# A change to a kernel

A Trainium2 kernel in Tile for eight cores. Each change is traced through the code before it is run; then its result is given, and at the end why.

## The inputs

From the reference program:

~~~python
kernel_name = 'mk_recurrent_d1_jaxref_r8_b316b1'
~~~

The reference program's inputs, by name, type and shape, before any split over the cores:

~~~text
L0_attn_u: bfloat16 [4, 256, 256]
L0_attn_W_in: bfloat16 [1156, 256]
L0_attn_W_conv: bfloat16 [640, 1, 4]
L0_attn_b_conv: bfloat16 [640]
L0_attn_dt_bias: bfloat16 [4]
L0_attn_A_log: bfloat16 [4]
L0_attn_D: bfloat16 [4]
L0_attn_norm_w: bfloat16 [512]
L0_attn_W_out: bfloat16 [256, 512]
L0_ffn_wg: bfloat16 [256, 8]
L0_ffn_fc1_w: bfloat16 [8, 256, 1024]
L0_ffn_fc1_b: bfloat16 [8, 1024]
L0_ffn_fc2_w: bfloat16 [8, 1024, 256]
L0_ffn_fc2_b: bfloat16 [8, 256]
~~~

## The kernel

This version passes the check below.

~~~python
import concourse.bass as bass
import concourse.tile as tile
from concourse import mybir
from concourse.libnrt import PhysicalAddress, get_dma_mask_from_physical, logical_to_physical_core_id
BF = mybir.dt.bfloat16
F32 = mybir.dt.float32
ACT = mybir.ActivationFunctionType
ALU = mybir.AluOpType
AX = mybir.AxisListType
ET = mybir.EngineType
GROUPS = [list(range(8))]
COLS = ((0, 128), (128, 256))
def input_shard_spec():
    e8 = ("core_a", "core_b", "hbm")
    return {
        "L0_ffn_fc1_w": (e8, None, None),
        "L0_ffn_fc1_b": (e8, None),
        "L0_ffn_fc2_w": (e8, None, None),
        "L0_ffn_fc2_b": (e8, None),
        "L0_attn_dt_bias": ("hbm",),
        "L0_attn_A_log": ("hbm",),
        "L0_attn_D": ("hbm",),
        "L0_attn_norm_w": ("hbm",),
        "L0_attn_W_out": (None, "hbm"),
    }
def route(arm, r):
    chip = arm.logical - arm.logical % 8
    here = logical_to_physical_core_id(arm.logical, arm.node_id_4, trn_type="TRN2")
    there = logical_to_physical_core_id(chip + r, arm.node_id_4, trn_type="TRN2")
    pa = PhysicalAddress.from_phys(there, node_id=arm.node_id_4)
    return dict(pid=pa.pnc, routing_id=pa.rid, dma_engine_mask=get_dma_mask_from_physical(here, there))
def lanes(arm, src, dst):
    chip = arm.logical - arm.logical % 8
    a, b = (logical_to_physical_core_id(chip + r, arm.node_id_4, trn_type="TRN2") for r in (src, dst))
    return get_dma_mask_from_physical(a, b).bit_count()
def kernel(tc, ins, outs):
    nc = tc.nc
    u = ins["L0_attn_u"][:].flatten_outer_dims()
    w_in, w_conv, b_conv = ins["L0_attn_W_in"], ins["L0_attn_W_conv"], ins["L0_attn_b_conv"]
    out = outs[0]
    V, S, G, T = nc.vector, nc.scalar, nc.gpsimd, nc.tensor
    with tc.sbuf_pool(name="sb", bufs=1) as sb, tc.psum_pool(name="ps", bufs=1) as ps:
        def pst(tag, name, shape=(128, 512), dtype=F32):
            return ps.tile(list(shape), dtype, name=name, tag=tag, bufs={"t": 2, "l": 1, "g": 2, "m": 3}[tag])
        def sbt(name, shape, dtype=BF):
            return sb.tile(list(shape), dtype, name=name)
        xa = sbt("xa", [128, 8, 260])
        x = xa[:, :, 0:256]
        xo = sbt("xo", [128, 256])
        wg = sbt("wg", [128, 2, 8])
        winx = sbt("winx", [128, 3, 256])
        winz = sbt("winz", [128, 2, 256])
        wdt = sbt("wdt", [2, 256])
        wcv = sbt("wcv", [128, 5, 4])
        fc1 = sbt("fc1", [128, 2, 1024])
        fc2 = sbt("fc2", [128, 8, 256])
        wout = sbt("wout", [128, 2, 256])
        nwr = sbt("nwr", [2, 128])
        dpar = sbt("dpar", [128, 2])
        alog = sbt("alog", [128, 2])
        dtb = sbt("dtb", [128, 2])
        b1 = sbt("b1", [128, 8])
        b2 = sbt("b2", [128, 256])
        bcv = sbt("bcv", [1, 640])
        ident = sbt("ident", [128, 128])
        ustr = sbt("ustr", [128, 128])
        n256 = sbt("n256", [128, 128])
        iota = sbt("iota", [128, 256])
        uif = sbt("uif", [128, 128])
        zero = sbt("zero", [128, 512])
        ones = sbt("ones", [128, 256])
        mean_w = sbt("mean_w", [128, 128])
        epst = sbt("epst", [128, 1], F32)
        onet = sbt("onet", [128, 1], F32)
        mhalf = sbt("mhalf", [128, 1], F32)
        c01 = sbt("c01", [128, 2], F32)
        mkp = sbt("mkp", [128, 17])
        xpre = sbt("xpre", [128, 3, 260])
        bcx = sbt("bcx", [128, 384])
        xr = u.rearrange("(n p) d -> p n d", p=128)
        sy = nc.sync.dma_start
        ysend = [sbt(f"ysend{q}", [128, 8, c1 - c0]) for q, (c0, c1) in enumerate(COLS)]
        yrecv = [sbt(f"yrecv{q}", [128, 8, c1 - c0]) for q, (c0, c1) in enumerate(COLS)]
        ssend = sbt("ssend", [128, 260])
        srecv = sbt("srecv", [128, 260])
        full = sbt("full", [128, 8, 256])
        def bc128(ap):
            return ap[:].unsqueeze(0).to_broadcast([128, 2])
        with tc.manual_schedule(engines={ET.SP}):
            for q in range(4):
                sy(out=x[:, 2 * q:2 * q + 2, :], in_=xr[:, 2 * q:2 * q + 2, :])
            pid = nc.sync.partition_id()
            par = pid % 2
            sy(out=wdt[:], in_=w_in[bass.ds(par * 2 + 1152, 2), :])
            sy(out=winx[:, 2, :], in_=w_in[1024:1152, :])
            sy(out=winx[:, 0:2, :], in_=w_in[bass.ds(par * 256 + 512, 256), :].rearrange("(t p) d -> p t d", p=128))
            sy(out=nwr[:], in_=ins["L0_attn_norm_w"][:].rearrange("(c p) -> c p", p=128))
            sy(out=winz[:], in_=w_in[bass.ds(par * 256, 256), :].rearrange("(t p) d -> p t d", p=128))
            sy(out=wcv[:], in_=w_conv[:, 0, :].rearrange("(t p) k -> p t k", p=128))
            sy(out=alog[:], in_=bc128(ins["L0_attn_A_log"]))
            sy(out=dtb[:], in_=bc128(ins["L0_attn_dt_bias"]))
            sy(out=fc1[:], in_=ins["L0_ffn_fc1_w"][0].rearrange("(k p) h -> p k h", p=128))
            sy(out=b1[:], in_=ins["L0_ffn_fc1_b"][0].rearrange("(p m) -> p m", m=8))
            sy(out=bcv[:], in_=b_conv[:].unsqueeze(0))
            sy(out=b2[:], in_=ins["L0_ffn_fc2_b"][0].unsqueeze(0).to_broadcast([128, 256]))
            sy(out=fc2[:], in_=ins["L0_ffn_fc2_w"][0].rearrange("(p m) d -> p m d", m=8))
            sy(out=dpar[:], in_=bc128(ins["L0_attn_D"]))
            sy(out=xo[:], in_=u[bass.ds(pid * 128, 128), :])
        ENG = {ET.PE, ET.Activation, ET.DVE, ET.Pool, ET.SP}
        with tc.manual_schedule(engines=ENG):
            S.preload_act_table_set("natural_log_exp_and_others")
            S.dma_start(out=wg[:], in_=ins["L0_ffn_wg"][:, :].rearrange("(k p) e -> p k e", p=128))
            apid = nc.scalar.partition_id()
            apar = apid % 2
            S.dma_start(out=wout[:], in_=ins["L0_attn_W_out"][:, :].rearrange("(t p) c -> p t c", p=128))
            V.memset(zero[:], 0.0)
            V.memset(mean_w[:], 1.0 / 256.0)
            V.memset(ones[:], 1.0)
            V.memset(epst[:], 1e-5)
            V.memset(onet[:], 1.0)
            V.memset(mhalf[:], -0.5)
            V.memset(c01[:, 0:1], 0.0)
            V.memset(c01[:, 1:2], 1.0)
            V.memset(mkp[:, 0:1], 0.0)
            V.memset(xpre[:, :, 0:4], 0.0)
            V.memset(bcx[:], 0.0)
            csb = sbt("csb", [128, 2, 128])
            neg = sbt("neg", [128, 128])
            wgs = sbt("wgs", [128, 2, 3, 10])
            V.memset(wgs[:, :, 0, 9:10], 1.0)
            V.memset(wgs[:, :, 1:3, 9:10], 0.0)
            vpid = nc.vector.partition_id()
            vb = vpid // 2
            ab = apid // 2
            ppid = nc.tensor.partition_id()
            pb = ppid // 2
            pp = ppid % 2
            def tri(out_, in_, step, cm, op, fill, n=128):
                G.affine_select(out=out_, in_=in_, pattern=[[step, n]], compare_op=op, fill=fill, base=0, channel_multiplier=cm)
            tri(ident[:], ones[:, 0:128], -1, 1, ALU.is_equal, 0.0)
            G.iota(iota[:], pattern=[[1, 256]], base=-256, channel_multiplier=0, allow_small_or_imprecise_dtypes=True)
            tri(ustr[:], ones[:, 0:128], 1, -1, ALU.is_gt, 0.0)
            G.tensor_scalar(out=n256[:], in0=ident[:], scalar1=-256.0, scalar2=None, op0=ALU.mult)
            tri(uif[:], ones[:, 0:128], 1, -1, ALU.is_ge, 0.0)
            t2 = sbt("t2", [128, 2])
            G.tensor_tensor(out=t2[:], in0=ident[:, 0:2], in1=ident[:, 2:4], op=ALU.add)
            G.tensor_tensor(out=t2[:], in0=t2[:], in1=ident[:, 4:6], op=ALU.add)
            sel = sbt("sel", [128, 2, 128])
            G.tensor_copy(out=sel[:], in_=t2[:].unsqueeze(2).to_broadcast([128, 2, 128]))
            selm = sbt("selm", [128, 2, 128])
            G.memset(neg[:], -1e30)
            G.memset(neg[0:6, :], 0.0)
            G.affine_select(out=neg[:], in_=neg[:], pattern=[[1, 128]], compare_op=ALU.is_gt, fill=0.0, base=6, channel_multiplier=-1)
            G.tensor_tensor(out=selm[:], in0=sel[:], in1=neg[:].unsqueeze(1).to_broadcast([128, 2, 128]), op=ALU.add)
            mc = sbt("mc", [128, 2, 6])
            G.memset(mc[:], -1e30)
            G.affine_select(out=mc[:], in_=mc[:], pattern=[[0, 2], [-1, 6]], compare_op=ALU.is_gt, fill=0.0, base=-122, channel_multiplier=1)
            G.tensor_copy(out=csb[:, :, 6:128], in_=ident[:, 0:122].unsqueeze(1).to_broadcast([128, 2, 122]))
            dz = pst("m", "dz")
            def dummy(n, w=512):
                for _ in range(n):
                    T.matmul(dz[:, 0:w], zero[:, 0:128], zero[:, 0:w], start=True, stop=True)
            dummy(2)
            st = sbt("st", [128, 8, 6], F32)
            xT = sbt("xT", [128, 2, 1024])
            lg_sb = sbt("lgs", [128, 8, 10], F32)
            def x_t(q, e):
                tp = pst("t" if q < 2 else "m", f"xtp{q}", (128, 2, 256), BF)
                for k in range(2):
                    for jj in range(2):
                        T.transpose(tp[:, k, jj * 128:(jj + 1) * 128], x[:, 2 * q + jj, k * 128:(k + 1) * 128], ident[:])
                if e is S:
                    S.copy(out=xT[:, :, q * 256:(q + 1) * 256], in_=tp[:])
                else:
                    V.tensor_copy(out=xT[:, :, q * 256:(q + 1) * 256], in_=tp[:])
            def stats(j):
                V.bn_stats(out=st[:, j, :], in_=x[:, j, :])
            x_t(0, S)
            wmp = pst("l", "wmp", (128, 8))
            for k in range(2):
                T.matmul(wmp[:], mean_w[:], wg[:, k, :], start=(k == 0), stop=(k == 1))
            r0 = sbt("r0", [128, 2, 8], F32)
            stats(0)
            stats(1)
            V.tensor_tensor(out=r0[:], in0=wg[:], in1=wmp[:].unsqueeze(1).to_broadcast([128, 2, 8]), op=ALU.subtract)
            V.tensor_copy(out=wgs[:, :, 0, 0:8], in_=r0[:])
            V.tensor_tensor(out=r0[:], in0=r0[:], in1=wgs[:, :, 0, 0:8], op=ALU.subtract)
            V.tensor_copy(out=wgs[:, :, 1, 0:8], in_=r0[:])
            V.tensor_tensor(out=wgs[:, :, 2, 0:8], in0=r0[:], in1=wgs[:, :, 1, 0:8], op=ALU.subtract)
            V.tensor_copy(out=wgs[:, :, :, 8:9], in_=wgs[:, :, :, bass.ds(vpid, 1)])
            x_t(1, S)
            x_t(2, S)
            stats(2)
            x_t(3, V)
            stats(3)
            dummy(1, 256)
            lg = pst("l", "lg", (128, 8, 30))
            def logits(q):
                for j in (2 * q, 2 * q + 1):
                    for k in range(2):
                        T.matmul(lg[:, j, :], xT[:, k, j * 128:(j + 1) * 128], wgs[:, k].rearrange("p t e -> p (t e)"),
                                 start=(k == 0), stop=(k == 1))
            winT = sbt("winT", [128, 2, 640])
            wdT = sbt("wdT", [128, 2, 2])
            wbp = pst("t", "wbp", (128, 2, 386), BF)
            for q in range(4):
                logits(q)
            for k in range(2):
                T.transpose(wbp[:, k, 384:386], wdt[:, k * 128:(k + 1) * 128], ident[0:2, 0:2])
            wdm = pst("m", "wdm", (128, 2))
            ss = sbt("ss", [128, 4], F32)
            sj = sbt("sj", [128, 256])
            def square(j):
                S.activation(out=sj[:], in_=x[:, j, :], func=ACT.Square, accum_out=ss[:, j - 4:j - 3])
            wdr = sbt("wdr", [128, 2, 2], F32)
            wds = sbt("wds", [128, 2, 2, 2])
            wdmS = sbt("wdmS", [128, 2], F32)
            wzo = pst("t", "wzo", (128, 4, 256), BF)
            for c in range(2):
                for t in range(2):
                    T.transpose(wzo[:, 2 + c, t * 128:(t + 1) * 128], wout[:, t, c * 128:(c + 1) * 128], ident[:])
            for k in range(2):
                T.transpose(wbp[:, k, 256:384], winx[:, 2, k * 128:(k + 1) * 128], ident[:])
            dummy(2)
            nw_p = pst("m", "nw_p", (128, 2), BF)
            T.transpose(nw_p[:], nwr[:], ident[0:2, 0:2])
            nwc = sbt("nwc", [128, 2], F32)
            dummy(1)
            square(4)
            square(5)
            for j in range(6, 8):
                square(j)
            S.copy(out=wdT[:], in_=wbp[:, :, 384:386])
            V.tensor_reduce(out=lg_sb[:], in_=lg[:].rearrange("p n (t e) -> p n e t", t=3), axis=AX.X, op=ALU.add)
            gt = sbt("gt", [128, 8, 8])
            V.tensor_tensor(out=gt[:], in0=lg_sb[:, :, 0:8], in1=lg_sb[:, :, 8:9].to_broadcast([128, 8, 8]), op=ALU.is_gt)
            smv = lg_sb[:, 4:8, 9:10]
            V.tensor_scalar(out=st[:, 4:8, 1:2], in0=smv, scalar1=1.0 / 256.0, scalar2=None, op0=ALU.mult)
            mu = sbt("mu", [128, 8, 1], F32)
            df = sbt("df", [128, 8, 1], F32)
            m2 = sbt("m2", [128, 8, 1], F32)
            rs = sbt("rs", [128, 8], F32)
            nmr = sbt("nmr", [128, 8], F32)
            lv = sbt("lv", [128, 8], F32)
            rank = sbt("rank", [128, 8], F32)
            V.tensor_reduce(out=rank[:], in_=gt[:], axis=AX.X, op=ALU.add)
            V.tensor_scalar(out=st[:, 4:8, 4:5], in0=smv, scalar1=1.0 / 256.0, scalar2=None, op0=ALU.mult)
            mk = mkp[:, 1:17]
            V.tensor_tensor(out=mk.rearrange("p (s n) -> p s n", s=2), in0=rank[:].unsqueeze(1).to_broadcast([128, 2, 8]),
                            in1=c01[:].unsqueeze(2).to_broadcast([128, 2, 8]), op=ALU.is_equal)
            V.tensor_tensor(out=df[:], in0=st[:, :, 1:2], in1=st[:, :, 4:5], op=ALU.subtract)
            sm2 = sbt("sm2", [128, 4], F32)
            V.scalar_tensor_tensor(out=sm2[:], in0=smv[:, :, 0], scalar=-1.0 / 256.0, in1=smv[:, :, 0], op0=ALU.mult, op1=ALU.mult)
            sc = sbt("sc", [128, 17])
            V.tensor_tensor_scan(out=sc[:], data0=ones[:, 0:17], data1=mkp[:], initial=0.0, op0=ALU.mult, op1=ALU.add)
            pos = pst("l", "pos", (128, 2, 8))
            T.matmul(pos[:], n256[:], mk, start=True, stop=False)
            T.matmul(pos[:], ustr[:], mk, start=False, stop=False)
            T.matmul(pos[:], ones[:, 0:128], sc[:, 0:16], start=False, stop=True)
            for k in range(2):
                T.matmul(wdm[:], mean_w[:], wdT[:, k, :], start=(k == 0), stop=(k == 1))
            S.copy(out=wdmS[:], in_=wdm[:])
            G.tensor_tensor(out=wdr[:], in0=wdT[:], in1=wdmS[:].unsqueeze(1).to_broadcast([128, 2, 2]), op=ALU.subtract)
            G.tensor_copy(out=wds[:, :, 0, :], in_=wdr[:])
            G.tensor_tensor(out=wds[:, :, 1, :], in0=wdr[:], in1=wds[:, :, 0, :], op=ALU.subtract)
            V.tensor_tensor(out=m2[:, 0:4], in0=st[:, 0:4, 2:3], in1=st[:, 0:4, 5:6], op=ALU.add)
            V.scalar_tensor_tensor(out=df[:], in0=df[:], scalar=64.0, in1=df[:], op0=ALU.mult, op1=ALU.mult)
            V.tensor_tensor(out=m2[:, 4:8, 0], in0=sm2[:], in1=ss[:], op=ALU.add)
            V.tensor_tensor(out=mu[:], in0=st[:, :, 1:2], in1=st[:, :, 4:5], op=ALU.add)
            V.tensor_tensor(out=m2[:], in0=m2[:], in1=df[:], op=ALU.add)
            posc = sbt("posc", [128, 8], F32)
            V.tensor_reduce(out=posc[:], in_=pos[:].rearrange("p s n -> p n s"), axis=AX.X, op=ALU.min)
            P = sbt("P", [128, 8, 256])
            def onehot(e, j):
                e.tensor_scalar(out=P[:, j, :], in0=iota[:], scalar1=posc[:, j:j + 1], scalar2=None, op0=ALU.is_equal)
            onehot(G, 7)
            onehot(V, 0)
            for k in range(2):
                for t in range(2):
                    T.transpose(wbp[:, k, t * 128:(t + 1) * 128], winx[:, t, k * 128:(k + 1) * 128], ident[:])
            for c in range(2):
                for t in range(2):
                    T.transpose(wzo[:, c, t * 128:(t + 1) * 128], winz[:, t, c * 128:(c + 1) * 128], ident[:])
            dt_p = pst("m", "dt_p", (128, 2, 4))
            wcx = sbt("wcx", [128, 3, 4])
            aexp = sbt("aexp", [128, 2], F32)
            S.activation(out=lv[:], in_=m2[:, :, 0], func=ACT.Ln, scale=1.0 / 256.0, bias=epst[:])
            S.copy(out=wcx[:, 2, :], in_=wcv[:, 4, :])
            S.activation(out=rs[:], in_=lv[:], func=ACT.Exp, scale=-0.5)
            S.activation(out=aexp[:], in_=alog[:], func=ACT.Exp)
            S.copy(out=xa[:, :, 256], in_=rs[:])
            S.copy(out=winT[:, :, 256:640], in_=wbp[:, :, 0:384])
            dps = [pst("g", f"dp{i}", (128, 260)) for i in range(2)]
            PT = sbt("PT", [128, 8, 2, 128])
            def disp(j, a, b):
                for i in range(2):
                    T.matmul(dps[i][:, a:b], P[:, j, i * 128:(i + 1) * 128], xa[:, j, a:b], start=(j == 0 and a == 0), stop=(j == 6))
            dv0, dv, da, de, du, dl, dd, dr, dq, dt = [sbt("sp%d" % i, [128, 4], F32) for i in range(10)]
            v22 = lambda t: t[:].rearrange("p (j h) -> p j h", j=2)
            m1 = sbt("m1", [128, 1], F32)
            qd = sbt("qd", [128, 8], F32)
            onehot(V, 1)
            onehot(V, 2)
            for j in range(3):
                disp(j, 0, 256)
            V.scalar_tensor_tensor(out=nmr[:], in0=mu[:, :, 0], scalar=-0.5, in1=rs[:], op0=ALU.mult, op1=ALU.mult)
            V.tensor_tensor(out=xa[:, :, 257], in0=rs[:], in1=xa[:, :, 256], op=ALU.subtract)
            V.tensor_copy(out=xa[:, :, 258], in_=nmr[:])
            V.tensor_scalar(out=nwc[:], in0=nw_p[:], scalar1=512.0 ** 0.5, scalar2=None, op0=ALU.mult)
            V.tensor_tensor(out=xa[:, :, 259], in0=nmr[:], in1=xa[:, :, 258], op=ALU.subtract)
            onehot(V, 3)
            onehot(V, 4)
            xnm = sbt("xnm", [128, 2, 256])
            for j in range(2):
                S.activation(out=xnm[:, j, :], in_=x[:, bass.ds(ab * 2 + j, 1), :].rearrange("p a f -> p (a f)"), func=ACT.Identity,
                             scale=rs[:, bass.ds(ab * 2 + j, 1)], bias=nmr[:, bass.ds(ab * 2 + j, 1)])
            onehot(V, 5)
            onehot(V, 6)
            for j in range(2):
                for k in range(2):
                    T.matmul(dt_p[:, j, :], xT[:, k, bass.ds(pb * 256 + j * 128, 128)], wds[:, k].rearrange("p t h -> p (t h)"),
                             start=(k == 0), stop=(k == 1))
            nc.sync.dma_start_transpose(out=PT[:].rearrange("p j c t -> p (j c) t"), in_=P[:].rearrange("p j s -> p (j s)"))
            for j in range(3):
                disp(j, 256, 260)
            for j in (3, 4, 7, 5, 6):
                disp(j, 0, 260)
            V.tensor_reduce(out=v22(dv0), in_=dt_p[:].rearrange("p j (t h) -> p j h t", t=2), axis=AX.X, op=ALU.add)
            V.tensor_reduce(out=m1[:], in_=lg_sb[:, bass.ds(vpid, 1), 0:8].rearrange("p a e -> p (a e)"), axis=AX.X, op=ALU.max)
            V.tensor_tensor(out=v22(dv), in0=v22(dv0), in1=rs[:, bass.ds(vb * 2, 2)].unsqueeze(2).to_broadcast([128, 2, 2]), op=ALU.mult)
            V.tensor_tensor(out=v22(dv), in0=v22(dv), in1=dtb[:].unsqueeze(1).to_broadcast([128, 2, 2]), op=ALU.add)
            V.tensor_scalar(out=qd[:], in0=lg_sb[:, bass.ds(vpid, 1), 0:8].rearrange("p a e -> p (a e)"), scalar1=m1[:], scalar2=rs[:, bass.ds(vpid, 1)], op0=ALU.subtract, op1=ALU.mult)
            V.scalar_tensor_tensor(out=da[:], in0=dv[:], scalar=-1.0, in1=dv[:], op0=ALU.mult, op1=ALU.min)
            woT = sbt("woT", [128, 2, 256])
            def wo_scale(c):
                V.tensor_scalar(out=woT[:, c, :], in0=wzo[:, 2 + c, :], scalar1=nwc[:, c:c + 1], scalar2=None, op0=ALU.mult)
            S.copy(out=wcx[:, 0:2, :], in_=wcv[:, bass.ds(apar * 2, 2), :])
            S.activation(out=de[:], in_=da[:], func=ACT.Exp)
            sl = sbt("sl", [128, 4], F32)
            ex = sbt("ex", [128, 8], F32)
            z8 = sbt("z8", [128, 1], F32)
            dn = sbt("dn", [128, 2, 256])
            S.activation(out=ex[:], in_=qd[:], func=ACT.Exp, accum_out=z8[:])
            V.tensor_reduce(out=sl[:, 0:2], in_=dps[0][:, 256:260].rearrange("p (a t) -> p a t", t=2), axis=AX.X, op=ALU.add)
            V.tensor_scalar(out=du[:], in0=de[:], scalar1=1.0, scalar2=None, op0=ALU.add)
            V.tensor_reduce(out=sl[:, 2:4], in_=dps[1][:, 256:260].rearrange("p (a t) -> p a t", t=2), axis=AX.X, op=ALU.add)
            V.tensor_scalar(out=dn[:, 0, :], in0=dps[0][:, 0:256], scalar1=sl[:, 0:1], scalar2=sl[:, 1:2], op0=ALU.mult, op1=ALU.add)
            S.activation(out=dl[:], in_=du[:], func=ACT.Ln)
            S.activation(out=dn[:, 1, :], in_=dps[1][:, 0:256], func=ACT.Identity, scale=sl[:, 2:3], bias=sl[:, 3:4])
            S.preload_act_table_set("gelu_apprx_tanh_and_others")
            mtp = pst("m", "mtp", (128, 2, 2, 128), BF)
            zs = sbt("zs", [128, 2, 256])
            zt = sbt("zt", [128, 2, 256])
            xmT = sbt("xmT", [128, 2, 256])
            for j in range(2):
                for k in range(2):
                    T.transpose(mtp[:, k, j, :], xnm[:, j, k * 128:(k + 1) * 128], ident[:])
            V.tensor_copy(out=xmT[:], in_=mtp[:].rearrange("p k j l -> p k (j l)"))
            dT = sbt("dT", [128, 2, 256])
            dtp = pst("t", "dtp", (128, 2, 256), BF)
            for i in range(2):
                for k in range(2):
                    T.transpose(dtp[:, k, i * 128:(i + 1) * 128], dn[:, i, k * 128:(k + 1) * 128], ident[:])
            V.tensor_copy(out=dT[:], in_=dtp[:])
            b1f = sbt("b1f", [128, 8], F32)
            G.tensor_copy(out=b1f[:], in_=b1[:])
            diag = sbt("diag", [128, 12, 128])
            def mk_diag(t0, t1):
                n = (t1 - t0) * 4
                G.tensor_tensor(out=diag[:, t0 * 4:t1 * 4], in0=ident[:].unsqueeze(1).to_broadcast([128, n, 128]),
                                in1=wcx[:, t0:t1].rearrange("p t k -> p (t k)").unsqueeze(2).to_broadcast([128, n, 128]), op=ALU.mult)
            mk_diag(2, 3)
            m8 = sbt("m8", [128, 8], F32)
            gs = sbt("gs", [128, 1], F32)
            ga = sbt("ga", [128, 8], F32)
            mk_diag(0, 2)
            adt = sbt("adt", [128, 2, 2], F32)
            def proj(xp, i, t):
                for k in range(2):
                    T.matmul(xp[:, i, :], winT[:, k, 256 + t * 128:384 + t * 128], xmT[:, k, :], start=(k == 0), stop=(k == 1))
            xc = sbt("xc", [128, 2, 256])
            bc = sbt("bc", [64, 2, 256])
            th = sbt("th", [128, 4, 256])
            hT = sbt("hT", [128, 8, 256])
            def ffn1(mm):
                if mm == 0:
                    hp = [pst("lg"[i], f"hp0{i}", (128, 256)) for i in range(2)]
                else:
                    hp = pst("g", f"hp{mm}", (128, 2, 256))
                    hp = [hp[:, 0, :], hp[:, 1, :]]
                for i in range(2):
                    m = mm * 2 + i
                    for k in range(2):
                        T.matmul(hp[i][:], fc1[:, k, m:1024:8], dT[:, k, :], start=(k == 0), stop=(k == 1))
                for i in range(2):
                    m = mm * 2 + i
                    S.activation(out=hT[:, m, :], in_=hp[i][:], func=ACT.Gelu_apprx_tanh, bias=b1f[:, m:m + 1])
            xp2 = pst("m", "xp2", (128, 1, 256))
            proj(xp2, 0, 2)
            V.tensor_copy(out=xpre[:, 2, 4:260], in_=xp2[:, 0, :])
            xp0 = pst("m", "xp0", (128, 2, 256))
            proj(xp0, 0, 0)
            ffn1(0)
            ffn1(1)
            proj(xp0, 1, 1)
            ffn1(2)
            vpar = vpid % 2
            V.tensor_copy(out=bcx[0:1, 0:256], in_=bcv[:, bass.ds(vpar * 256, 256)])
            V.tensor_copy(out=bcx[0:1, 256:384], in_=bcv[:, 512:640])
            V.tensor_scalar(out=dd[:], in0=du[:], scalar1=-1.0, scalar2=1e-30, op0=ALU.add, op1=ALU.add)
            V.max(out=m8[:], in_=ex[:])
            V.reciprocal(out=dr[:], in_=dd[:])
            V.tensor_tensor(out=gs[:], in0=m8[:, 0:1], in1=m8[:, 1:2], op=ALU.add)
            V.tensor_tensor(out=dr[:], in0=dr[:], in1=de[:], op=ALU.mult)
            V.scalar_tensor_tensor(out=gs[:], in0=z8[:], scalar=1e-9, in1=gs[:], op0=ALU.mult, op1=ALU.max)
            V.scalar_tensor_tensor(out=dq[:], in0=dl[:], scalar=1e-30, in1=dr[:], op0=ALU.add, op1=ALU.mult)
            V.reciprocal(out=gs[:], in_=gs[:])
            V.scalar_tensor_tensor(out=dt[:], in0=dv[:], scalar=0.0, in1=dq[:], op0=ALU.max, op1=ALU.add)
            V.tensor_scalar(out=ga[:], in0=ex[:], scalar1=gs[:], scalar2=None, op0=ALU.mult)
            V.scalar_tensor_tensor(out=adt[:], in0=v22(dt), scalar=-1.0,
                                   in1=aexp[:].unsqueeze(1).to_broadcast([128, 2, 2]), op0=ALU.mult, op1=ALU.mult)
            V.tensor_copy(out=xpre[:, 0:2, 4:260], in_=xp0[:])
            V.tensor_copy(out=winT[:, :, 0:256], in_=wzo[:, 0:2, :])
            ads = sbt("ads", [128, 2, 3, 2])
            ar = sbt("ar", [128, 2, 2], F32)
            G.tensor_copy(out=ads[:, :, 0, :], in_=adt[:])
            G.tensor_tensor(out=ar[:], in0=adt[:], in1=ads[:, :, 0, :], op=ALU.subtract)
            G.tensor_copy(out=ads[:, :, 1, :], in_=ar[:])
            G.tensor_tensor(out=ads[:, :, 2, :], in0=ar[:], in1=ads[:, :, 1, :], op=ALU.subtract)
            bcp = pst("m", "bcp", (128, 256))
            for k in range(4):
                T.matmul(bcp[:], diag[:, 8 + k, :], xpre[:, 2, 1 + k:257 + k], start=(k == 0), stop=False)
            T.matmul(bcp[:], bcx[:, 256:384], ones[:], start=False, stop=True)
            S.activation(out=th[:, 2, :], in_=bcp[:], func=ACT.Tanh, scale=0.5)
            ffn1(3)
            cown = sbt("cown", [128, 2, 2], F32)
            cc_p = pst("l", "cc_p", (128, 2, 3, 2))
            av = lambda j: ads[:, j].rearrange("p t h -> p (t h)")
            T.matmul(cc_p[:, 0].rearrange("p t h -> p (t h)"), uif[:], av(0), start=True, stop=True)
            T.matmul(cc_p[:, 1].rearrange("p t h -> p (t h)"), uif[:], av(1), start=True, stop=False)
            T.matmul(cc_p[:, 1].rearrange("p t h -> p (t h)"), ones[:, 0:128], av(0), start=False, stop=True)
            V.tensor_reduce(out=cown[:], in_=cc_p[:].rearrange("p j t h -> p j h t"), axis=AX.X, op=ALU.add)
            for i in range(2):
                V.scalar_tensor_tensor(out=bc[:, i, :], in0=th[i * 64:(i + 1) * 64, 2, :], scalar=1.0, in1=bcp[i * 64:(i + 1) * 64, :],
                                       op0=ALU.add, op1=ALU.mult)
            wo_scale(0)
            wo_scale(1)
            csv = csb[:, :, 0:6].rearrange("p j (t h) -> p j t h", t=3)
            cr1 = sbt("cr1", [128, 2, 2], F32)
            bias = sbt("bias", [128, 2, 2], F32)
            G.tensor_copy(out=csv[:, :, 0, :], in_=cown[:])
            G.tensor_tensor(out=cr1[:], in0=cown[:], in1=csv[:, :, 0, :], op=ALU.subtract)
            G.tensor_copy(out=csv[:, :, 1, :], in_=cr1[:])
            G.tensor_tensor(out=csv[:, :, 2, :], in0=cr1[:], in1=csv[:, :, 1, :], op=ALU.subtract)
            G.tensor_scalar(out=bias[:], in0=cown[:], scalar1=-1.0, scalar2=None, op0=ALU.mult)
            G.memset(yrecv[1][:, 0, 0:1], 0.0)
            dph = sbt("dph", [128, 2], F32)
            G.tensor_scalar(out=dph[:], in0=dpar[:], scalar1=0.5, scalar2=None, op0=ALU.mult)
            dI = sbt("dI", [128, 2, 128])
            G.tensor_tensor(out=dI[:], in0=ident[:].unsqueeze(1).to_broadcast([128, 2, 128]),
                            in1=dph[:].unsqueeze(2).to_broadcast([128, 2, 128]), op=ALU.mult)
            gd = sbt("gd", [128, 8, 128])
            G.tensor_tensor(out=gd[:], in0=ident[:].unsqueeze(1).to_broadcast([128, 8, 128]),
                            in1=ga[:].unsqueeze(2).to_broadcast([128, 8, 128]), op=ALU.mult)
            cp = pst("m", "cp", (128, 2, 256))
            for t in range(2):
                for k in range(4):
                    T.matmul(cp[:, t, :], diag[:, t * 4 + k, :], xpre[:, t, 1 + k:257 + k], start=(k == 0), stop=False)
                T.matmul(cp[:, t, :], bcx[:, t * 128:(t + 1) * 128], ones[:], start=False, stop=True)
            S.activation(out=th[:, 0:2, :], in_=cp[:], func=ACT.Tanh, scale=0.5)
            S.preload_act_table_set("exp_and_others")
            ct_p = pst("t", "ct_p", (128, 2, 128), BF)
            for j in range(2):
                T.transpose(ct_p[:, j, :], csb[:, j], ident[:])
            cT = sbt("cT", [128, 256])
            V.tensor_copy(out=cT[:], in_=ct_p[:].rearrange("p j l -> p (j l)"))
            V.scalar_tensor_tensor(out=xc[:], in0=th[:, 0:2, :], scalar=1.0, in1=cp[:], op0=ALU.add, op1=ALU.mult)
            zp = pst("m", "zp", (128, 2, 256))
            for t in range(2):
                for k in range(2):
                    T.matmul(zp[:, t, :], winT[:, k, t * 128:(t + 1) * 128], xmT[:, k, :], start=(k == 0), stop=(k == 1))
            E = sbt("E", [128, 2, 384])
            def decay(h):
                dif = pst("lt"[h], f"dif{h}", (128, 384))
                T.matmul(dif[:, 0:128], selm[:, h, :], cT[:, 0:128], start=True, stop=False)
                T.matmul(dif[:, 128:256], sel[:, h, :], cT[:, 128:256], start=False, stop=False)
                T.matmul(dif[:, 256:384], selm[:, h, :], cT[:, 128:256], start=False, stop=False)
                T.matmul(dif[:].rearrange("p (b l) -> p b l", b=3)[:, 0:3:2, 122:128], ident[:], mc[:], start=False, stop=True)
                S.activation(out=E[:, h, 0:256], in_=dif[:, 0:256], func=ACT.Exp, bias=bias[:, 0, h:h + 1])
                S.activation(out=E[:, h, 256:384], in_=dif[:, 256:384], func=ACT.Exp, bias=bias[:, 1, h:h + 1])
            decay(0)
            decay(1)
            g_p = pst("m", "g_p", (128, 384))
            T.matmul(g_p[:, 0:256], bc[:, 0, 0:128], bc[:, 1, :], start=True, stop=True)
            T.matmul(g_p[:, 256:384], bc[:, 0, 128:256], bc[:, 1, 128:256], start=True, stop=True)
            Gm = sbt("Gm", [128, 384])
            V.tensor_scalar(out=Gm[:], in0=g_p[:], scalar1=0.125, scalar2=None, op0=ALU.mult)
            eo = sbt("eo", [128, 2, 256])
            eps = []
            def ffn2(i, a, b):
                if a == 0:
                    eps.append(pst("g", f"ep{i}", (128, 256)))
                    if i == 1:
                        T.matmul(eps[i][:], ident[:], b2[:], start=True, stop=False)
                for m in range(a, b):
                    T.matmul(eps[i][:], hT[:, m, i * 128:(i + 1) * 128], fc2[:, m, :], start=(i == 0 and m == 0), stop=(m == 7))
            ffn2(0, 0, 4)
            xkp = pst("t", "xkp", (128, 4, 128), BF)
            for j in range(2):
                for h in range(2):
                    T.transpose(xkp[:, j * 2 + h, :], xc[:, h, j * 128:(j + 1) * 128], ident[:])
            S.activation(out=zt[:], in_=zp[:], func=ACT.Tanh, scale=0.5)
            xtk = sbt("xtk", [128, 4, 128])
            V.tensor_tensor(out=xtk[:], in0=xkp[:], in1=dt[:].unsqueeze(2).to_broadcast([128, 4, 128]), op=ALU.mult)
            MT = sbt("MT", [128, 2, 384])
            V.tensor_tensor(out=MT[:, 0, :], in0=E[:, 0, :], in1=Gm[:], op=ALU.mult)
            ffn2(0, 4, 8)
            V.tensor_tensor(out=eo[:, 0, :], in0=eps[0][:], in1=b2[:], op=ALU.add)
            V.tensor_tensor(out=MT[:, 1, :], in0=E[:, 1, :], in1=Gm[:], op=ALU.mult)
            ffn2(1, 0, 8)
            V.scalar_tensor_tensor(out=zs[:], in0=zt[:], scalar=1.0, in1=zp[:], op0=ALU.add, op1=ALU.mult)
            S.copy(out=eo[:, 1, :], in_=eps[1][:])
            y_p = pst("m", "y_p", (128, 2, 256))
            for h in range(2):
                T.matmul(y_p[:, h, :], dI[:, h, :], xc[:, h, :], start=True, stop=False)
                T.matmul(y_p[:, h, :], xtk[:, h, :], MT[:, h, 0:256], start=False, stop=False)
                T.matmul(y_p[:, h, 128:256], xtk[:, 2 + h, :], MT[:, h, 256:384], start=False, stop=True)
            gT = sbt("gT", [128, 2, 256])
            V.tensor_tensor(out=gT[:], in0=y_p[:], in1=zs[:], op=ALU.mult)
            G.memset(full[:], 0.0)
            gsq = sbt("gsq", [128, 2, 256])
            so_p = pst("m", "so_p", (128, 256))
            mo_p = pst("t", "mo_p", (128, 1))
            V.tensor_tensor(out=gsq[:], in0=gT[:], in1=gT[:], op=ALU.mult)
            PIECES = (((0, 3, "g", S), (3, 5, "g", S), (5, 7, "t", S), (7, 8, "t", V)),
                      ((0, 2, "g", V), (2, 5, "g", S), (5, 7, "t", V), (7, 8, "t", S)))
            def scatter(q):
                c0, c1 = COLS[q]
                for a, b, tag, e in PIECES[q]:
                    yp = pst(tag, f"yp{q}{a}", (128, b - a, c1 - c0))
                    for j in range(a, b):
                        for c in range(2):
                            T.matmul(yp[:, j - a, :], PT[:, j, c, :], eo[:, c, c0:c1],
                                     start=(c == 0), stop=(c == 1))
                    if e is V:
                        V.tensor_copy(out=ysend[q][:, a:b, :], in_=yp[:])
                    else:
                        S.copy(out=ysend[q][:, a:b, :], in_=yp[:])
            scatter(0)
            for c in range(2):
                T.matmul(so_p[:], gT[:, c, bass.ds((1 - pp) * 128, 128)], woT[:, c, :], start=(c == 0), stop=(c == 1))
            S.copy(out=ssend[:, 0:256], in_=so_p[:])
            for c in range(2):
                T.matmul(mo_p[:], gsq[:, c, bass.ds((1 - pp) * 128, 128)], ones[:, 0:1], start=(c == 0), stop=(c == 1))
            V.memset(ssend[:, 258:260], 0.0)
            V.tensor_copy(out=ssend[:, 256:257], in_=mo_p[:])
            V.tensor_tensor(out=ssend[:, 257:258], in0=mo_p[:], in1=ssend[:, 256:257], op=ALU.subtract)
            scatter(1)
            warm = sbt("warm", [128, 1])
            S.activation(out=warm[:], in_=ysend[1][:, 7, 0:1], func=ACT.Silu)
        with tc.collective(replica_groups=GROUPS, shared_outs=[yrecv[0][:], yrecv[1][:], srecv[:]], sems=4, stream="a") as cc:
            ya, yb, pair, done = cc.sems
            n = cc.remote_dma_broadcast_einops(yrecv[0][:], ysend[0][:], remote_sem=ya, local_sem=done, rearrange="R p S f -> S p R f")
            for arm in tc.SwitchCoreId([ET.Pool]):
                me = arm.logical % 8
                cc.remote_dma(srecv[:], ssend[:], remote_sem=pair, local_sem=done, **route(arm, me ^ 1))
                cc.wait_inc(done, lanes(arm, me, me ^ 1), acquire_for_writing=[ssend[:]])
                cc.wait_inc(pair, lanes(arm, me ^ 1, me), acquire=[srecv[:]])
            cc.remote_dma_broadcast_einops(yrecv[1][:], ysend[1][:], remote_sem=yb, rearrange="R p S f -> S p R f")
            cc.wait_inc(ya, n, acquire=[yrecv[0][:]])
            cc.wait_inc(yb, n, acquire=[yrecv[1][:]])
            cc.wait_inc(done, nc.gpsimd.remote_dma_broadcast_local_sem_inc, acquire_for_writing=[ysend[0][:]], block_collective=True)
        with tc.manual_schedule(engines=ENG):
            st_p = pst("g", "st_p", (128, 256))
            mt_p = pst("t", "mt_p", (128, 1))
            for c in range(2):
                T.matmul(st_p[:], gT[:, c, bass.ds(pp * 128, 128)], woT[:, c, :], start=(c == 0), stop=False)
            for c in range(2):
                T.matmul(mt_p[:], gsq[:, c, bass.ds(pp * 128, 128)], ones[:, 0:1], start=(c == 0), stop=False)
            for c in range(2):
                T.matmul(mt_p[:], ident[:], srecv[:, 256 + c:257 + c], start=False, stop=(c == 1))
            T.matmul(st_p[:], ident[:], srecv[:, 0:256], start=False, stop=True)
            msv = sbt("msv", [128, 1], F32)
            V.tensor_scalar(out=msv[:], in0=mt_p[:], scalar1=1.6e-4 * 128.0, scalar2=None, op0=ALU.add)
            rrs = sbt("rrs", [128, 1], F32)
            G.tensor_tensor(out=rrs[:], in0=msv[:], in1=mhalf[:], op=ALU.pow)
            s2 = sbt("s2", [128, 256], F32)
            V.tensor_scalar(out=s2[:], in0=st_p[:], scalar1=rrs[:], scalar2=None, op0=ALU.mult)
            sy_ = sbt("sy", [128, 256], F32)
            dlt = sbt("dlt", [128, 256], F32)
            fin = sbt("fin", [128, 256])
            for q in range(2):
                c0, c1 = COLS[q]
                fy = pst("lg"[q], f"fy{q}", (128, c1 - c0))
                for r in range(8):
                    T.matmul(fy[:], gd[:, r, :], yrecv[q][:, r, :], start=(r == 0), stop=(r == 7))
                S.activation(out=sy_[:, c0:c1], in_=fy[:], func=ACT.Silu)
                V.tensor_tensor(out=dlt[:, c0:c1], in0=sy_[:, c0:c1], in1=s2[:, c0:c1], op=ALU.mult)
                V.tensor_tensor(out=fin[:, c0:c1], in0=dlt[:, c0:c1], in1=xo[:, c0:c1], op=ALU.add)
        with tc.collective(replica_groups=GROUPS, shared_outs=[full[:]], sems=4, stream="b") as cc:
            for arm in tc.SwitchCoreId([ET.Pool]):
                me = arm.logical % 8
                for q in range(4):
                    cc.remote_dma(full[q * 32:q * 32 + 32, me, :], fin[q * 32:q * 32 + 32, :], remote_sem=cc.sems[q], **route(arm, 0))
                if me == 0:
                    for q in range(4):
                        cc.wait_inc(cc.sems[q], sum(lanes(arm, r, 0) for r in range(8)), acquire=[full[q * 32:q * 32 + 32]])
        outr = out[:].flatten_outer_dims().rearrange("(n p) d -> p n d", p=128)
        for q in range(4):
            nc.sync.dma_start(out=outr[q * 32:q * 32 + 32], in_=full[q * 32:q * 32 + 32])
~~~

## The check

Each version is built for the chip and then run in the instruction-level simulator with its race detector on. The run must end, and the outputs must be finite and agree with the reference within bounds. A version can fail by a data race, a semaphore race, a deadlock, NaN or inf, wrong values, a read of memory that it has not written, or a refusal by the build. The simulator fills memory that was never written with NaN and refuses most reads of bytes that still belong to an earlier tile. Tile gives a tile its slot at its first write; tiles of one tag take their slots in the order in which the code first writes them, while other ready work may be reordered; a deadlock over slots is found when the kernel is built.

## Change 1, to the kernel above

~~~diff
--- before.py
+++ after.py
@@ -314,8 +314,6 @@
             for j in range(2):
                 S.activation(out=xnm[:, j, :], in_=x[:, bass.ds(ab * 2 + j, 1), :].rearrange("p a f -> p (a f)"), func=ACT.Identity,
                              scale=rs[:, bass.ds(ab * 2 + j, 1)], bias=nmr[:, bass.ds(ab * 2 + j, 1)])
-            onehot(V, 5)
-            onehot(V, 6)
             for j in range(2):
                 for k in range(2):
                     T.matmul(dt_p[:, j, :], xT[:, k, bass.ds(pb * 256 + j * 128, 128)], wds[:, k].rearrange("p t h -> p (t h)"),
@@ -323,14 +321,16 @@
             nc.sync.dma_start_transpose(out=PT[:].rearrange("p j c t -> p (j c) t"), in_=P[:].rearrange("p j s -> p (j s)"))
             for j in range(3):
                 disp(j, 256, 260)
+            V.tensor_reduce(out=v22(dv0), in_=dt_p[:].rearrange("p j (t h) -> p j h t", t=2), axis=AX.X, op=ALU.add)
+            onehot(V, 5)
+            V.tensor_tensor(out=v22(dv), in0=v22(dv0), in1=rs[:, bass.ds(vb * 2, 2)].unsqueeze(2).to_broadcast([128, 2, 2]), op=ALU.mult)
+            onehot(V, 6)
+            V.tensor_tensor(out=v22(dv), in0=v22(dv), in1=dtb[:].unsqueeze(1).to_broadcast([128, 2, 2]), op=ALU.add)
+            V.scalar_tensor_tensor(out=da[:], in0=dv[:], scalar=-1.0, in1=dv[:], op0=ALU.mult, op1=ALU.min)
             for j in (3, 4, 7, 5, 6):
                 disp(j, 0, 260)
-            V.tensor_reduce(out=v22(dv0), in_=dt_p[:].rearrange("p j (t h) -> p j h t", t=2), axis=AX.X, op=ALU.add)
             V.tensor_reduce(out=m1[:], in_=lg_sb[:, bass.ds(vpid, 1), 0:8].rearrange("p a e -> p (a e)"), axis=AX.X, op=ALU.max)
-            V.tensor_tensor(out=v22(dv), in0=v22(dv0), in1=rs[:, bass.ds(vb * 2, 2)].unsqueeze(2).to_broadcast([128, 2, 2]), op=ALU.mult)
-            V.tensor_tensor(out=v22(dv), in0=v22(dv), in1=dtb[:].unsqueeze(1).to_broadcast([128, 2, 2]), op=ALU.add)
             V.tensor_scalar(out=qd[:], in0=lg_sb[:, bass.ds(vpid, 1), 0:8].rearrange("p a e -> p (a e)"), scalar1=m1[:], scalar2=rs[:, bass.ds(vpid, 1)], op0=ALU.subtract, op1=ALU.mult)
-            V.scalar_tensor_tensor(out=da[:], in0=dv[:], scalar=-1.0, in1=dv[:], op0=ALU.mult, op1=ALU.min)
             woT = sbt("woT", [128, 2, 256])
             def wo_scale(c):
                 V.tensor_scalar(out=woT[:, c, :], in0=wzo[:, 2 + c, :], scalar1=nwc[:, c:c + 1], scalar2=None, op0=ALU.mult)
@@ -340,12 +340,12 @@
             ex = sbt("ex", [128, 8], F32)
             z8 = sbt("z8", [128, 1], F32)
             dn = sbt("dn", [128, 2, 256])
+            S.activation(out=dl[:], in_=du[:], func=ACT.Ln)
             S.activation(out=ex[:], in_=qd[:], func=ACT.Exp, accum_out=z8[:])
+            V.tensor_scalar(out=du[:], in0=de[:], scalar1=1.0, scalar2=None, op0=ALU.add)
             V.tensor_reduce(out=sl[:, 0:2], in_=dps[0][:, 256:260].rearrange("p (a t) -> p a t", t=2), axis=AX.X, op=ALU.add)
-            V.tensor_scalar(out=du[:], in0=de[:], scalar1=1.0, scalar2=None, op0=ALU.add)
             V.tensor_reduce(out=sl[:, 2:4], in_=dps[1][:, 256:260].rearrange("p (a t) -> p a t", t=2), axis=AX.X, op=ALU.add)
             V.tensor_scalar(out=dn[:, 0, :], in0=dps[0][:, 0:256], scalar1=sl[:, 0:1], scalar2=sl[:, 1:2], op0=ALU.mult, op1=ALU.add)
-            S.activation(out=dl[:], in_=du[:], func=ACT.Ln)
             S.activation(out=dn[:, 1, :], in_=dps[1][:, 0:256], func=ACT.Identity, scale=sl[:, 2:3], bias=sl[:, 3:4])
             S.preload_act_table_set("gelu_apprx_tanh_and_others")
             mtp = pst("m", "mtp", (128, 2, 2, 128), BF)
@@ -467,8 +467,8 @@
                 for k in range(4):
                     T.matmul(cp[:, t, :], diag[:, t * 4 + k, :], xpre[:, t, 1 + k:257 + k], start=(k == 0), stop=False)
                 T.matmul(cp[:, t, :], bcx[:, t * 128:(t + 1) * 128], ones[:], start=False, stop=True)
+            S.preload_act_table_set("exp_and_others")
             S.activation(out=th[:, 0:2, :], in_=cp[:], func=ACT.Tanh, scale=0.5)
-            S.preload_act_table_set("exp_and_others")
             ct_p = pst("t", "ct_p", (128, 2, 128), BF)
             for j in range(2):
                 T.transpose(ct_p[:, j, :], csb[:, j], ident[:])
@@ -530,13 +530,13 @@
             G.memset(full[:], 0.0)
             gsq = sbt("gsq", [128, 2, 256])
             so_p = pst("m", "so_p", (128, 256))
-            mo_p = pst("t", "mo_p", (128, 1))
+            mo_p = pst("l", "mo_p", (128, 1))
             V.tensor_tensor(out=gsq[:], in0=gT[:], in1=gT[:], op=ALU.mult)
             PIECES = (((0, 3, "g", S), (3, 5, "g", S), (5, 7, "t", S), (7, 8, "t", V)),
                       ((0, 2, "g", V), (2, 5, "g", S), (5, 7, "t", V), (7, 8, "t", S)))
-            def scatter(q):
+            def scatter(q, p0, p1):
                 c0, c1 = COLS[q]
-                for a, b, tag, e in PIECES[q]:
+                for a, b, tag, e in PIECES[q][p0:p1]:
                     yp = pst(tag, f"yp{q}{a}", (128, b - a, c1 - c0))
                     for j in range(a, b):
                         for c in range(2):
@@ -546,16 +546,17 @@
                         V.tensor_copy(out=ysend[q][:, a:b, :], in_=yp[:])
                     else:
                         S.copy(out=ysend[q][:, a:b, :], in_=yp[:])
-            scatter(0)
+            scatter(0, 0, 4)
             for c in range(2):
                 T.matmul(so_p[:], gT[:, c, bass.ds((1 - pp) * 128, 128)], woT[:, c, :], start=(c == 0), stop=(c == 1))
             S.copy(out=ssend[:, 0:256], in_=so_p[:])
+            scatter(1, 0, 1)
             for c in range(2):
                 T.matmul(mo_p[:], gsq[:, c, bass.ds((1 - pp) * 128, 128)], ones[:, 0:1], start=(c == 0), stop=(c == 1))
             V.memset(ssend[:, 258:260], 0.0)
             V.tensor_copy(out=ssend[:, 256:257], in_=mo_p[:])
             V.tensor_tensor(out=ssend[:, 257:258], in0=mo_p[:], in1=ssend[:, 256:257], op=ALU.subtract)
-            scatter(1)
+            scatter(1, 1, 4)
             warm = sbt("warm", [128, 1])
             S.activation(out=warm[:], in_=ysend[1][:, 7, 0:1], func=ACT.Silu)
         with tc.collective(replica_groups=GROUPS, shared_outs=[yrecv[0][:], yrecv[1][:], srecv[:]], sems=4, stream="a") as cc:
~~~

### Trace

1. The hunks in order.
 - Hunk 1 removes `onehot(V, 5)` and `onehot(V, 6)` from before the `dt_p` matmuls.
 - Hunk 2 puts them after `dma_start_transpose(out=PT..., in_=P...)` and the three `disp(j, 256, 260)`, interleaved with `dv0`, `dv`, `da`.
 - Hunk 3 puts `S.activation(out=dl[:], in_=du[:], func=ACT.Ln)` ahead of `V.tensor_scalar(out=du[:], ...)`.
 - Hunk 4 swaps `preload_act_table_set("exp_and_others")` with the Tanh on `cp`.
 - Hunk 5 moves `mo_p` from tag "t" to "l".
 - Hunks 6 and 7 split `scatter(1)` into pieces 0:1 and 1:4 around the `mo_p` matmuls.

2. Transpose against `onehot`. Is `P[:, 5]` and `P[:, 6]` written before the transpose reads it? `P` is `[128, 8, 256]`; the DMA reads `P[:].rearrange("p j s -> p (j s)")`, all eight j. Written earlier in the code: 7 by G, 0, 1, 2, 3, 4 by V. Slices 5 and 6 are written only by lines that now stand after the transpose. Tile derives dependencies from the order in which instructions are traced: a read traced first has no RAW edge to a later write, and the later write gets a WAR edge to the read. So the DMA waits for slices 0-4 and 7 and then reads 5 and 6. `P` has one slot and its own tag, and nothing else writes it, so those bytes, 2 x 256 bf16 per partition, have never been written. The simulator fills them with NaN. This is met on every schedule that keeps traced dependencies, and the manual schedule keeps code order besides.

3. Consequence within `PT`. `PT[:, 5]` and `PT[:, 6]` would be transposes of unwritten bytes. They feed `T.matmul(yp[:, j - a, :], PT[:, j, c, :], eo[:, c, c0:c1])` for j = 5, 6, whose NaN would go through `ysend` and `yrecv`. The read itself comes earlier, at the DMA.

4. `disp` for 5 and 6: `for j in (3, 4, 7, 5, 6)` stands after both `onehot` lines, so its reads are ordered behind those writes. PSUM start at j == 0 and stop at j == 6 are unchanged. This place closes.

5. `dl` and `du`. Who writes `du` before the Ln? The only writer is `V.tensor_scalar(out=du[:], in0=de[:], scalar1=1.0...)`, which now follows. `du` is `sp%d` with its own name and one slot, so it too is unwritten memory when the Ln reads it. The V write then gets a WAR wait on the Ln. `dl` enters `dq`, then `dt`. This is a second read of unwritten bytes, independent of the first.

6. Which is earlier? The SP transpose waits for `onehot(V, 4)` and earlier. The Ln sits on the Activation queue after `de`, which needs `da`, and `da` follows `onehot(V, 5)`, which itself waits by WAR for the transpose to have read `P`. So the transpose read comes first, and the Ln read would follow. Both are of one class.

7. Does the WAR make a cycle? `onehot(V, 5)` waits on the DMA; the DMA waits on `onehot(V, 4)` and G's slice 7, both earlier on their queues. The DMA does not depend on `da` or `disp`. No cycle forms.

8. The preload swap. Tanh runs after `exp_and_others`; the Trainium skill, ScalarE: Activation LUTs, lists tanh in that set. `ffn1(3)`'s gelu precedes it. It closes.

9. `mo_p` on "l", with one buffer. The tag's order by first write is ... `cc_p`, `dif0`, `mo_p`, `fy0`. `dif0` is read by the two `E[:, 0]` Exps before `mo_p` is written; `mo_p` is read by two V ops before `fy0`. Shape (128, 1) F32 fits one bank. On tag "t", `mo_p` leaves the sequence `dif1, xkp, yp05, yp07, ...`, with two slots, so each piece waits until a slot of the tag is free. No loop.

10. Split scatter. `scatter(1, 0, 1)` writes `yp10` on "g", two buffers, evacuated by V ahead of the `mo_p` copies; its matmuls are before the `mo_p` matmuls on PE. `ysend[1][:, 0:2]` and, later, 2:8 are all covered once. `warm` reads index 7 after its write. It closes.

11. Weighing: steps 2 and 5 are certain reads of memory that nothing has written, the transpose being first. NaN would follow in `PT` and `dt`, but the check names a read of unwritten memory for itself. The forecast is a failure at the read by the transpose of `P` slices 5 and 6.

Verdict before the run: it reads memory that it has not written, or goes out of bounds (chance of passing: 2 in 100).

### Result

The version read memory that it had not written, or went out of bounds.

~~~text
concourse.bass_interp.WorkerFailure: Worker process crashed during simulation: 1 (exit code 1), 2 (exit code 1), 3 (exit code 1), 4 (exit code 1), 5 (exit code 1), 6 (exit code 1), 7 (exit code 1), 8 (exit code 1)
Worker 1 raised RuntimeError: Attempt to read data for sbuf tensor P_336 (id: 75) accessed memory that's partially uninitialized
(The other workers' errors are in this exception's `raised`, and on stderr.)
~~~

## Trying a fix

Step 2 found it: P_336 is `P`, and its partially uninitialized part is slices 5 and 6 at `dma_start_transpose`. Step 5 found the same slip at `du`. The repair must put both writes before their reads; moving the transpose keeps the new Vector interleaving.

~~~diff
--- before.py
+++ after.py
@@ -319,5 +319,4 @@
                     T.matmul(dt_p[:, j, :], xT[:, k, bass.ds(pb * 256 + j * 128, 128)], wds[:, k].rearrange("p t h -> p (t h)"),
                              start=(k == 0), stop=(k == 1))
-            nc.sync.dma_start_transpose(out=PT[:].rearrange("p j c t -> p (j c) t"), in_=P[:].rearrange("p j s -> p (j s)"))
             for j in range(3):
                 disp(j, 256, 260)
@@ -326,4 +325,5 @@
             V.tensor_tensor(out=v22(dv), in0=v22(dv0), in1=rs[:, bass.ds(vb * 2, 2)].unsqueeze(2).to_broadcast([128, 2, 2]), op=ALU.mult)
             onehot(V, 6)
+            nc.sync.dma_start_transpose(out=PT[:].rearrange("p j c t -> p (j c) t"), in_=P[:].rearrange("p j s -> p (j s)"))
             V.tensor_tensor(out=v22(dv), in0=v22(dv), in1=dtb[:].unsqueeze(1).to_broadcast([128, 2, 2]), op=ALU.add)
             V.scalar_tensor_tensor(out=da[:], in0=dv[:], scalar=-1.0, in1=dv[:], op0=ALU.mult, op1=ALU.min)
@@ -341,7 +341,7 @@
             z8 = sbt("z8", [128, 1], F32)
             dn = sbt("dn", [128, 2, 256])
+            V.tensor_scalar(out=du[:], in0=de[:], scalar1=1.0, scalar2=None, op0=ALU.add)
             S.activation(out=dl[:], in_=du[:], func=ACT.Ln)
             S.activation(out=ex[:], in_=qd[:], func=ACT.Exp, accum_out=z8[:])
-            V.tensor_scalar(out=du[:], in0=de[:], scalar1=1.0, scalar2=None, op0=ALU.add)
             V.tensor_reduce(out=sl[:, 0:2], in_=dps[0][:, 256:260].rearrange("p (a t) -> p a t", t=2), axis=AX.X, op=ALU.add)
             V.tensor_reduce(out=sl[:, 2:4], in_=dps[1][:, 256:260].rearrange("p (a t) -> p a t", t=2), axis=AX.X, op=ALU.add)
~~~

All eight slices of `P` are now written before the transpose is traced, and `du` is written before the Ln. The new waits run Activation `de`, Vector `du`, Activation `dl`, with `qd` already queued ahead of `du`, so no cycle forms. `dv0` needs only the earlier `dt_p` matmuls. What remains is a hidden fault in the `mo_p` tag move, the table swap or the split scatter; each traces clean, so a pass is likely. Chance of passing: 91 in 100.

The patched version passed the check.

The patch cures both misordered reads and passes in the simulator; it was not run on a chip. It adds no order beyond the two dependencies. The interleaving of `onehot` with `dv0` and `dv` stays, as does the Ln ahead of the Exp into `ex`. The transpose's early place in the code is given up. The table swap, the move of `mo_p` and the split `scatter` passed together, and no run tested one alone.

## Why change 1 failed

Tile takes dependencies from program order: a read waits for the writes traced before it, not for later ones, and a later write waits for the read. This comes from its tracing of reads and writes. Before the change, `onehot(V, 5)` and `onehot(V, 6)` stood above the transpose, and the write of `du` above the Ln.

A chip would be harmed too (not run): by the code's order, `PT` takes whatever SBUF held for slices 5 and 6, and `scatter` multiplies it into the result.

The trace in hindsight. The forecast was right. Step 2 decided it, by counting the slices written against those read. Step 6 puts the transpose's read before the Ln's, which fits a message about `P` and not `du`. Step 5's `du` fault is real by the code, but no run showed it alone, and the patched version removes it by writing `du` first. Steps 8, 9 and 10 foresaw no failure from the changes that they treat, and the pass of the patched version, in which those changes remain, agrees with them in the simulator. Step 1 miscounts: the diff has six hunks, and the split of `scatter` lies in hunks 5 and 6, not in 6 and 7; nothing else in the trace rests on that count.

To carry over. When writes of single slices move past an instruction that reads the whole tile, or a reader moves above a tile's sole writer, list every slice read and check that each is written earlier in program order.
